# A change to a kernel

A Trainium2 kernel in raw Bass. Each change is traced through the code before it is run; then its result is given, and at the end why.

## The inputs

The reference program's inputs, by name, type and shape:

~~~text
x: float32 [8, 512, 512]
ctx_1024: float32 [8, 512, 512]
g_xattn: float32 [1]
g_ffn: float32 [1]
L0_xattn_Wq: float32 [512, 512]
L0_xattn_bq: float32 [512]
L0_xattn_Wk: float32 [512, 512]
L0_xattn_bk: float32 [512]
L0_xattn_Wv: float32 [512, 512]
L0_xattn_bv: float32 [512]
L0_xattn_Wo: float32 [512, 512]
L0_xattn_bo: float32 [512]
L0_xattn_w1: float32 [64, 3]
L0_xattn_b1: float32 [64]
L0_xattn_w2: float32 [64, 64]
L0_xattn_b2: float32 [64]
L0_xattn_w3: float32 [1, 64]
L0_xattn_b3: float32 [1]
L0_ffn_w1: float32 [2048, 512]
L0_ffn_w2: float32 [512, 2048]
~~~

## The kernel

This version passes the check below. Parts that the changes do not touch are left out, as marked.

~~~python
import math
from contextlib import ExitStack
import concourse.bass as bass
from concourse import mybir
F32 = mybir.dt.float32
F16 = mybir.dt.float16
F8 = mybir.dt.float8e4
ALU = mybir.AluOpType
ACT = mybir.ActivationFunctionType
AX = mybir.AxisListType
P = 128
B, S, D = 8, 512, 512
H, DK = 16, 32
HID = 2048
DH = 64
T = S // P
C = D // P
KC = HID // P
NB = HID // S
G4 = P // DK
EPS = 1e-5
WSCALE = 64.0
QSCALE = 1.0 / math.sqrt(DK)
LOG_T_MIN, LOG_T_MAX = math.log(0.1), math.log(10.0)
SHIFT = 3 * DK
MAGIC = float(3 * 2 ** 22 + 0x6600)
OFFSET = 1536.0
SETS = C * T
A_SETS = 40
A_DENSE = (2,) * (C + T) + (1,) * (T + C)
assert A_SETS + sum(A_DENSE) == H * T
LINKS_NORM, LINKS_W, LINKS_M, LINKS_F = 5 * C, 6, 11, 5 * T
SETUP_STEPS = G4 + 2 + 8
class Turn:
    def __init__(self, step, first):
        self.step, self.first = step, first
    def __add__(self, n):
        return Turn(self.step, self.first + n)
    def __sub__(self, n):
        return Turn(self.step, self.first - n)
    def __mul__(self, n):
        return Turn(self.step * n, self.first * n)
class Waits:
    def __init__(self, eng, stood):
        self.eng, self.stood, self.multiples, self.turn = eng, stood, {}, None
        self.value = eng.alloc_register("wait_value")
    def start_turn(self, turn):
        self.turn, self.fresh = turn, set()
    def wait_ge(self, semaphore, value):
        if not isinstance(value, Turn):
            self.eng.wait_ge(semaphore, value)
            return
        if value.step not in self.fresh:
            if value.step not in self.multiples:
                self.multiples[value.step] = self.eng.alloc_register(f"turn_times_{value.step}")
            self.eng.reg_mul(self.multiples[value.step], self.turn, value.step)
            self.fresh.add(value.step)
        self.eng.reg_add(self.value, self.multiples[value.step], value.first)
        self.eng.wait_ge(semaphore, self.value)
    def stand(self):
        if self.turn is not None and self.fresh:
            self.eng.sem_inc(self.stood, 1)
def bank_uses(has_s, has_p, has_b, has_a):
    def some(stage, count, present=True):
        return [(stage, k) for k in range(count)] if present else []
    uses = some("S", 2, has_s) + some("K", C, has_p) + some("V", T, has_p) + some("W", T, has_b)
    uses += some("X", T, has_p) + some("Q", C, has_p)[:2] + some("xq", T, has_b) + some("Q", C, has_p)[2:]
    if has_b:
        uses += some("up0", NB)
    uses += some("M", 2, has_a)
    if has_b:
        uses += some("up1", NB)
    if has_a:
        uses += [("M", 2)]
    for t in range(T):
        if has_b:
            uses += some(f"turn{t}", 2)
            if t > 0:
                uses += [(f"down{t - 1}", 0)]
            if t + 2 < T:
                uses += some(f"up{t + 2}", NB)
        if has_a and t == 0:
            uses += [("M", 3)]
    uses += some(f"down{T - 1}", 1, has_b)
    return {use: n for n, use in enumerate(uses)}
USES = {-1: bank_uses(False, True, False, False), 0: bank_uses(True, True, False, True),
        1: bank_uses(False, True, True, True), 7: bank_uses(False, False, True, True),
        8: bank_uses(False, False, True, False)}
USES_ALL = len(USES[1])
MM = 4
assert USES_ALL % MM == 0
UNUSED = -(len(USES[-1]) + len(USES[0])) % MM
STARTS = {-1: UNUSED, 0: UNUSED + len(USES[-1]), 1: UNUSED + len(USES[-1]) + len(USES[0])}
STARTS[7] = STARTS[1] + 6 * USES_ALL
STARTS[8] = STARTS[7] + len(USES[7])
def mm_use(i, stage, k=0):
    if isinstance(i, int) and not 1 <= i <= 6:
        n = STARTS[i] + USES[i][stage, k]
        return n % MM, n // MM
    n = STARTS[1] + USES[1][stage, k]
    return n % MM, (i - 1) * (USES_ALL // MM) + n // MM
def nth(b, per, k):
    return (b + 1) * per + k
class Chain:
    def __init__(self, waits, sem, per, b):
        self.waits, self.sem, self.per, self.base, self.n = waits, sem, per, nth(b, per, 0), 0
    def link(self, instruction):
        instruction.then_inc(self.sem, 1)
        self.n += 1
        self.waits.wait_ge(self.sem, self.base + self.n)
    def end(self):
        assert self.n == self.per, (self.n, self.per)
def iterations(eng, waits, body):
    body(-1, 1)
    body(0, 0)
    with eng.Fori(0, 3) as turn:
        waits.start_turn(turn)
        body(Turn(2, 1), 1)
        body(Turn(2, 2), 0)
    waits.turn = None
    body(7, 1)
    body(8, 0)
def stages(i):
    if isinstance(i, int):
        return 0 <= i < B, 1 <= i <= B, i + 1 < B
    return True, True, True
def flamingo_kernel(nc, x, ctxT, g_xattn, g_ffn, WqT, bq, WkT, bk, WvT, bv, WoT, bo,
                    w1T, b1, w2T, b2, w3T, b3, f1T, f2T, out):
    with ExitStack() as ctx:
        def sb(name, shape, dt=F32):
            return ctx.enter_context(nc.sbuf_tensor(name, shape, dt))
        def sem(name):
            return ctx.enter_context(nc.semaphore(name))
# ... lines 134 to 153 left out
        part_pos = region3[:, 0, :]
        part_neg = region3[:, 1, :]
# ... lines 156 to 178 left out
        w2s = sb("w2s", [DH, DH])
# ... lines 180 to 193 left out
        zinv = sb("zinv", [P, S // DK])
# ... lines 195 to 200 left out
        hid1 = sb("hid1", [DH, H])
        hid2 = sb("hid2", [DH, H])
# ... lines 203 to 215 left out
        def bank(name):
            return ctx.enter_context(nc.psum_tensor(name, [P, S], F32))
# ... lines 218 to 221 left out
        mm_ps = mm_own + b_ps
        oz_ps = [mm_own, [o_ps, z_ps]]
# ... lines 224 to 233 left out
        mm_full = [sem(f"mm_full{n}") for n in range(MM)]
        mm_free = [sem(f"mm_free{n}") for n in range(MM)]
        per = {}
        def per_batch(name, events):
            s = sem(name)
            per[name] = (s, events)
            return s
# ... lines 241 to 246 left out
        set_used = per_batch("set_used", SETS)
        o_norm = per_batch("o_norm", C)
        y_sum = per_batch("y_sum", C)
        y_hi = per_batch("y_hi", C)
        y_done = per_batch("y_done", C)
# ... lines 252 to 276 left out
        def slot_of(n):
            return (n % G4) * C + n // G4
        def dense_tiles(point):
            first = A_SETS + sum(A_DENSE[:point])
            return range(first, first + A_DENSE[point])
        def set_tiles(s):
            first = A_SETS * s // SETS
            return {g: first + g for g in range(A_SETS * (s + 1) // SETS - first)}
# ... lines 285 to 288 left out
            def at(b):
                return b if isinstance(b, int) else sp_waits.turn * b.step + b.first
            def load_x(b):
                if isinstance(b, int) and b == 1:
                    sp_waits.wait_ge(f_tern, 8)
                elif not (isinstance(b, int) and b == 0):
                    sp_waits.wait_ge(set_used, nth(b - 2, SETS, SETS))
                sp.dma_start(xin[:, :, :], x[at(b)].rearrange("(t p) d -> p t d", p=P)).then_inc(x_in, 16)
            def load_c(b, c):
                sp_waits.wait_ge(c_done, nth(b, C, c - 1))
                sp.dma_start(cin[:, c % 2, :], ctxT[at(b), c * P:(c + 1) * P, :]) \
                    .then_inc(c_in[c % 2], 16)
            def load_res(b):
                sp_waits.wait_ge(out_done, (b + 1) * 16 * T)
                sp.dma_start(xres[:, :, :], x[at(b)].rearrange("(t p) d -> p t d", p=P)).then_inc(res_in, 16)
            def stack(b, par):
                for stage, dst, s_in, first in ((stage_k, kst[par], kst_in, 0), (stage_q, qst[par], qst_in, C)):
                    sp_waits.wait_ge(qk_lo_done, nth(b, 2 * C, first + C))
                    for slot, part in enumerate((0, 0, 1) if first == 0 else (0, 1, 0)):
                        for g in range(G4):
                            sp.dma_start(dst[slot * DK:(slot + 1) * DK, g * C:(g + 1) * C, :],
                                         stage[g * DK:(g + 1) * DK, part, :, :]).then_inc(s_in, 16)
# ... lines 311 to 353 left out
            def load_w(n, wT):
                sp.dma_start(w_from[n].rearrange("p (c n) -> p c n", c=C),
                             wT.rearrange("(c p) n -> p c n", p=P)).then_inc(w_in[n], 16)
# ... lines 357 to 380 left out
        SMALL_LOADS = 12 * 16
        @block.gpsimd
        def _(pool):
# ... lines 384 to 400 left out
            def split_c(b, c):
                pool_waits.wait_ge(c_in[c % 2], b * (16 * C // 2) + 16 * (c // 2 + 1))
                pool_waits.stand()
                pool.tensor_copy(c_hi[:, c, :], cin[:, c % 2, :]).then_inc(c_half, 1)
                pool_waits.wait_ge(c_half, nth(b, C, c + 1))
                pool.tensor_tensor(c_lo[:, c, :], cin[:, c % 2, :], c_hi[:, c, :], ALU.subtract).then_inc(c_done, 1)
            def split_y(b, G):
                pool_waits.wait_ge(o_norm, nth(b, C, G + 1))
                pool.tensor_tensor(part_pos, part_pos, part_neg, ALU.add).then_inc(y_sum, 1)
                pool_waits.wait_ge(y_sum, nth(b, C, G + 1))
                pool_waits.stand()
                pool.tensor_copy(yT[:, 0, G, :], part_pos).then_inc(y_hi, 1)
                pool_waits.wait_ge(y_hi, nth(b, C, G + 1))
                pool.tensor_tensor(yT[:, 1, G, :], part_pos, yT[:, 0, G, :], ALU.subtract).then_inc(y_done, 1)
            def inverse_deviation(b, mv, mv_done, with_eps, rstd, done):
                pool_waits.wait_ge(mv_done, nth(b, 1, 1))
                pool_waits.stand()
                pool.tensor_scalar(rstd[:, :], mv[:, :, 1], EPS, None, ALU.add).then_inc(with_eps, 1)
                pool_waits.wait_ge(with_eps, nth(b, 1, 1))
                pool.tensor_tensor(rstd[:, :], rstd[:, :], neg_half[:, :], ALU.pow).then_inc(done, 1)
            def body(i, par):
# ... lines 422 to 428 left out
                    ins.then_inc(res_ready, 1)
                for s in range(SETS):
                    if has_b and s % T == 1 and s > 1:
                        split_y(i - 1, s // T - 1)
                    if has_p and s % T == 0:
                        split_c(i + 1, s // T)
                if has_b:
                    split_y(i - 1, C - 1)
                def split_qk(n):
                    pool_waits.wait_ge(qk_hi_done, nth(i + 1, 2 * C, n + 1))
                    stage = stage_k if n < C else stage_q
                    pool.tensor_tensor(stage[:, 1, n % C, :], qk32[:, n % 2, :], stage[:, 0, n % C, :],
                                       ALU.subtract).then_inc(qk_lo_done, 1)
                def split_x(t):
                    pool_waits.wait_ge(x_hi_done, nth(i + 1, T, t + 1))
                    pool.tensor_tensor(x_split[t][:, 1, :], xin[:, t, :], x_split[t][:, 0, :], ALU.subtract) \
                        .then_inc(x_lo_done, 1)
                if has_p:
                    for n in range(C):
                        split_qk(n)
                    inverse_deviation(i + 1, mv1, mv1_done, var1_eps, rstd1, rstd1_done)
                    for t in range(T):
                        split_x(t)
                if has_b:
                    inverse_deviation(i - 1, mv2, mv2_done, var2_eps, rstd2, rstd2_done)
                if has_p:
# ... lines 455 to 466 left out
        def _(act):
            act_waits = Waits(act, stood)
            def weight_hi(n, name):
                act_waits.wait_ge(w_in[name], 16)
                nc.scalar.activation(w_hi[name][:, :, :].rearrange("p c n -> p (c n)"), w_from[name],
                                     ACT.Copy, scale=WSCALE).then_inc(w_hi_done, 1)
# ... lines 473 to 478 left out
            def first_exp(b, k):
                n, t = k // T, k % T
                act_waits.wait_ge(a_max, nth(b, H * T, k + 1))
                act_waits.wait_ge(a_stat, nth(b, H * T, k - 1))
                nc.scalar.activation(etile[:, k % 2, :], a_ps[k % 2][:, :], ACT.Exp,
                                     bias=nmax[:, slot_of(n), t:t + 1], scale=1.0).then_inc(a_exp, 1)
            def second_exp(b, s, g):
                slot = slot_of(G4 * (s // T) + g)
                act_waits.wait_ge(b_full, nth(b, H * T, G4 * s + g + 1))
                if s == 0 and g == 0:
                    act_waits.wait_ge(inv2t_done, nth(b, 1, 1))
                if g == 0:
                    act_waits.wait_ge(set_used, nth(b, SETS, s - 1))
                nc.scalar.activation(probs[:, s % 2, g, :], b_ps[g % 2][:, :], ACT.Exp,
                                     scale=inv2t[:, slot:slot + 1]).then_inc(b_exp, 1)
            def body(i, par):
# ... lines 495 to 505 left out
                def tiles_a(point):
                    for k in dense_tiles(point) if has_a else ():
                        first_exp(i, k)
                def qk_out(n, stage):
                    kq = 1 if n < C else 0
                    bank_n, before = mm_use(i, stage, n % C)
                    act_waits.wait_ge(mm_full[bank_n], before + 1)
                    if n >= 2:
                        act_waits.wait_ge(qk_lo_done, nth(i + 1, 2 * C, n - 1))
                    nc.scalar.activation(qk32[:, n % 2, :], mm_ps[bank_n][:, :], ACT.Identity,
                                         bias=bqk[:, kq, n % C:n % C + 1],
                                         scale=(1.0 if kq else QSCALE) / WSCALE,
                                         accum_out=qksum[1 - par][:, kq * C + n % C:kq * C + n % C + 1]) \
                        .then_inc(mm_free[bank_n], 1)
# ... lines 520 to 541 left out
                for n in range(C):
# ... lines 543 to 545 left out
                    for t in range(1, T, 2) if has_b and n == 1 else ():
                        bank_n, before = mm_use(i, "xq", t)
                        act_waits.wait_ge(mm_full[bank_n], before + 1)
                        nc.scalar.activation(xqT[:, :, t * P:(t + 1) * P], mm_16[bank_n][:, 0:C, :], ACT.Copy,
                                             bias=-OFFSET).then_inc(mm_free[bank_n], 1)
                def mlp(n, hid):
                    bank_n, before = mm_use(i, "M", n + 1)
                    act_waits.wait_ge(mm_full[bank_n], before + 1)
                    nc.scalar.activation(hid[:, :], mm_ps[bank_n][0:DH, 0:H], ACT.Gelu,
                                         bias=b12[:, n:n + 1]).then_inc(mm_free[bank_n], 1)
                def gelus(t):
                    if t >= 2:
                        act_waits.wait_ge(hq_done, nth(i - 1, T, t - 1))
                    if t == 1 and has_p:
                        act_waits.wait_ge(qst_in, (i + 2) * 16 * 3 * G4)
                    for n in range(NB):
                        bank_n, before = mm_use(i, f"up{t}", n)
                        act_waits.wait_ge(mm_full[bank_n], before + 1)
                        nc.scalar.activation(hbuf[t % 2][:, n * S:(n + 1) * S], mm_ps[bank_n][:, :],
                                             ACT.Gelu, scale=xmax[:, 3, t:t + 1]).then_inc(mm_free[bank_n], 1)
                def hidden_out(t):
                    if t == 0 and has_p:
                        act_waits.wait_ge(qk_lo_done, nth(i + 1, 2 * C, 2 * C))
                    if t == 1 and has_p:
                        act_waits.wait_ge(kst_in, (i + 2) * 16 * 3 * G4)
                    bank_n, before = mm_use(i, f"turn{t}", 0)
                    act_waits.wait_ge(mm_full[bank_n], before + 1)
                    nc.scalar.activation(hT[t % 2][:, 0:KC // 2, :], mm_16[bank_n], ACT.Copy, bias=-OFFSET) \
                        .then_inc(mm_free[bank_n], 1)
                if has_b:
                    gelus(0)
                if has_a:
                    bank_n, before = mm_use(i, "M", 0)
                    act_waits.wait_ge(mm_full[bank_n], before + 1)
                    nc.scalar.activation(mrow[:, :], mm_ps[bank_n][0:H * T, 0:P], ACT.Copy) \
                        .then_inc(mm_free[bank_n], 1)
                    mlp(0, hid1)
                if has_b:
                    gelus(1)
                if has_a:
                    mlp(1, hid2)
                if has_b:
                    for t in range(T):
                        hidden_out(t)
                        if t + 2 < T:
                            gelus(t + 2)
                if has_a:
                    act_waits.wait_ge(logt_done, nth(i, 1, 1))
                    nc.scalar.activation(expt[:, :], logt[:, :], ACT.Exp, scale=-1.0).then_inc(expt_done, 1)
            iterations(act, act_waits, body)
        @block.vector
        def _(dve):
            dve_waits = Waits(dve, stood)
            vec = nc.vector
            dve_waits.wait_ge(ident_in, 7)
            for g in range(G4):
                vec.memset(qmask[g * DK:(g + 1) * DK, g:g + 1], 1.0).then_inc(setup_dve, 1)
            for p in range(2):
                vec.memset(kst[p][SHIFT:SHIFT + 1, :, :], 1.0).then_inc(setup_dve, 1)
            def weight_lo(n, name):
                dve_waits.wait_ge(w_hi_done, n + 1)
                vec.scalar_tensor_tensor(out=w_lo[name][:, :, :].rearrange("p c n -> p (c n)"),
                                         in0=w_from[name], scalar=WSCALE,
                                         in1=w_hi[name][:, :, :].rearrange("p c n -> p (c n)"),
                                         op0=ALU.mult, op1=ALU.subtract).then_inc(w_lo_done, 1)
# ... lines 611 to 613 left out
            dve_waits.wait_ge(small_in, SMALL_LOADS)
            vec.tensor_scalar(bqk[:, 0, :], bqk[:, 0, :], QSCALE, None, ALU.mult).then_inc(setup_dve, 1)
            for f, factor in enumerate((1.0 / (S * S), -1.0 / S, 1.0 / (S * (S - 1.0) * (S / 2) ** 2))):
                vec.tensor_scalar(w1r[:, f, :], w1r[:, f, :], factor, None, ALU.mult).then_inc(setup_dve, 1)
            vec.tensor_scalar(w3s[:, :], ones32[0:DH, :], w3c[:, 0:1], None, ALU.mult).then_inc(setup_dve, 1)
            dve_waits.wait_ge(setup_tanh, 1)
            vec.tensor_scalar(bo_row[:, :], bo_row[:, :], tg[:, 0:1], None, ALU.mult).then_inc(setup_dve, 1)
            vec.tensor_scalar(tg_w[:, :], tg[:, 0:1], 1.0 / WSCALE, None, ALU.mult).then_inc(setup_dve, 1)
            vec.tensor_scalar(tg[:, 1:2], tg[:, 1:2], 1.0 / 127.0, None, ALU.mult).then_inc(setup_dve, 1)
            weight_lo(2, "q")
            weight_lo(3, "o")
            def row_max(b, k):
                dve_waits.wait_ge(a_full, nth(b, H * T, k + 1))
                vec.tensor_reduce(nmax[:, slot_of(k // T), k % T:k % T + 1], a_ps[k % 2][:, :], AX.X, ALU.max,
                                  negate=True).then_inc(a_max, 1)
            def row_stat(b, k):
                dve_waits.wait_ge(a_exp, nth(b, H * T, k + 1))
                vec.bn_stats(stat[:, slot_of(k // T) * T + k % T, :], etile[:, k % 2, :]).then_inc(a_stat, 1)
            def tile_a(b, k):
                row_max(b, k)
                if k > 0:
                    row_stat(b, k - 1)
            def normalise(b, G):
                c = Chain(dve_waits, norm_link, LINKS_NORM, b)
                c.n = 5 * G
                dve_waits.wait_ge(set_used, nth(b, SETS, T * (G + 1)))
                dve_waits.wait_ge(y_done, nth(b, C, G))
                c.link(vec.transpose(part_neg, oz_ps[G % 2][1][:, :]))
                c.link(vec.tensor_scalar(zinv[:, :], part_neg.rearrange("p (j c) -> p j c", c=DK)[:, :, 0],
                                         1e-30, None, ALU.max))
                c.link(vec.reciprocal(zinv[:, :], zinv[:, :]))
                c.link(vec.transpose(part_neg, zinv[:, :].unsqueeze(2).broadcast_to([P, S // DK, DK])))
                c.link(vec.scalar_tensor_tensor(out=part_pos, in0=oz_ps[G % 2][0][:, :], scalar=0.0, in1=part_neg,
                                                op0=ALU.max, op1=ALU.mult))
                vec.scalar_tensor_tensor(out=part_neg, in0=oz_ps[G % 2][0][:, :], scalar=0.0, in1=part_neg,
                                         op0=ALU.min, op1=ALU.mult).then_inc(o_norm, 1)
            def features(b, par):
                c = Chain(dve_waits, m_link, LINKS_M, b)
                dve_waits.wait_ge(a_stat, nth(b, H * T, H * T))
                total, diff, square, inv = (mstep[:, k, :] for k in range(4))
                c.link(vec.tensor_tensor(total, stat[:, :, 1], stat[:, :, 4], ALU.add))
                c.link(vec.tensor_tensor(diff, stat[:, :, 1], stat[:, :, 4], ALU.subtract))
                c.link(vec.tensor_tensor(diff, diff, diff, ALU.mult))
                c.link(vec.tensor_tensor(square, stat[:, :, 2], stat[:, :, 5], ALU.add))
                c.link(vec.scalar_tensor_tensor(out=square, in0=diff, scalar=S / 4.0, in1=square,
                                                op0=ALU.mult, op1=ALU.add))
                c.link(vec.tensor_tensor(total, total, total, ALU.mult))
                c.link(vec.reciprocal(inv, total))
                c.link(vec.tensor_tensor(square, square, inv, ALU.mult))
                c.link(vec.tensor_tensor(qkprod[:, :], qksum[par][:, 0:C], qksum[par][:, C:2 * C], ALU.mult))
                c.link(vec.tensor_tensor(feat[:, 0, :].rearrange("p (g c) -> p g c", g=G4),
                                         qkprod[:, :].unsqueeze(1).broadcast_to([P, G4, C]),
                                         qmask[:, :].unsqueeze(2).broadcast_to([P, G4, C]), ALU.mult))
                c.link(vec.tensor_reduce(feat[:, 1, :], nmax[:, :, :], AX.X, ALU.add))
                vec.tensor_reduce(feat[:, 2, :], square.rearrange("p (h t) -> p h t", t=T), AX.X, ALU.add) \
                    .then_inc(feat_done, 1)
                c.end()
            def residual(i, t):
                if t == 0:
                    dve_waits.wait_ge(res_ready, nth(i - 1, 1, 1))
                bank_n, before = mm_use(i, "W", t)
                dve_waits.wait_ge(mm_full[bank_n], before + 1)
                vec.scalar_tensor_tensor(out=xres[:, t, :], in0=mm_ps[bank_n][:, :], scalar=tg_w[:, 0:1],
                                         in1=xres[:, t, :], op0=ALU.mult, op1=ALU.add) \
                    .then_inc(mm_free[bank_n], 1)
            def residual_stat(i, t):
                bank_n, before = mm_use(i, "W", t)
                dve_waits.wait_ge(mm_free[bank_n], before + 1)
                return vec.bn_stats(st6[:, t, :], xres[:, t, :])
            def norm_residual(b, c, has_p):
                dve_waits.wait_ge(mv2_done, nth(b, 1, 1))
                dve_waits.wait_ge(rstd2_done, nth(b, 1, 1))
                if has_p:
                    dve_waits.wait_ge(x_lo_done, nth(b + 2, T, T))
                for t in range(T):
                    ins = vec.tensor_scalar(xq[:, t, :], xres[:, t, :], mv2[:, t, 0:1], rstd2[:, t:t + 1],
                                            ALU.subtract, ALU.mult)
                c.link(ins)
            def quantise_x(b, c):
                c.link(vec.tensor_reduce(xmax[:, 0, :], xq[:, :, :], AX.X, ALU.max, apply_absolute_value=True))
                c.link(vec.tensor_scalar(xmax[:, 0, :], xmax[:, 0, :], EPS, None, ALU.max))
                vec.tensor_scalar(xmax[:, 3, :], xmax[:, 0, :], s1_127[:, 0:1], None, ALU.mult)
                c.link(vec.reciprocal(xmax[:, 1, :], xmax[:, 0, :]))
                c.link(vec.tensor_scalar(xmax[:, 2, :], xmax[:, 1, :], 127.0, None, ALU.mult))
                for t in range(T):
                    vec.tensor_scalar(xq[:, t, :], xq[:, t, :], xmax[:, 2, t:t + 1], MAGIC,
                                      ALU.mult, ALU.add).then_inc(xq_done, 1)
                c.end()
            def norm_x(i, t, has_b):
                b = i + 1
                if t == 0 and has_b:
                    dve_waits.wait_ge(y_done, nth(i - 1, C, C))
                vec.tensor_scalar(x_split[t][:, 0, :], xin[:, t, :], mv1[:, t, 0:1], rstd1[:, t:t + 1],
                                  ALU.subtract, ALU.mult)
                vec.tensor_scalar(xin[:, t, :], xin[:, t, :], mv1[:, t, 0:1], rstd1[:, t:t + 1],
                                  ALU.subtract, ALU.mult).then_inc(x_hi_done, 1)
            def stat_x(b):
                dve_waits.wait_ge(x_in, (b + 1) * 16)
                for t in range(T):
                    ins = vec.bn_stats(st6[:, t, :], xin[:, t, :])
                ins.then_inc(p_link, 1)
                dve_waits.wait_ge(p_link, nth(b, 1, 1))
                dve_waits.stand()
                for t in range(T):
                    ins = vec.bn_aggr(mv1[:, t, :], st6[:, t, :])
                ins.then_inc(mv1_done, 1)
            def qk_hi(i, stage_name, n):
                bank_n, before = mm_use(i, stage_name, n)
                dve_waits.wait_ge(mm_free[bank_n], before + 1)
                stage = stage_q if stage_name == "Q" else stage_k
                vec.tensor_copy(stage[:, 0, n, :], qk32[:, n % 2, :]).then_inc(qk_hi_done, 1)
            def temperature(i):
                bank_n, before = mm_use(i, "M", 3)
                dve_waits.wait_ge(mm_full[bank_n], before + 1)
                vec.tensor_scalar(logt[:, :], mm_ps[bank_n][:, 0:H], b3s[:, 0:1], LOG_T_MAX,
                                  ALU.add, ALU.min).then_inc(mm_free[bank_n], 1)
                dve_waits.wait_ge(mm_free[bank_n], before + 1)
                vec.tensor_scalar(logt[:, :], logt[:, :], LOG_T_MIN, None, ALU.max).then_inc(logt_done, 1)
            def turned_xq(i):
                for t in range(0, T, 2):
                    bank_n, before = mm_use(i, "xq", t)
                    dve_waits.wait_ge(mm_full[bank_n], before + 1)
                    vec.tensor_scalar(xqT[:, :, t * P:(t + 1) * P], mm_16[bank_n][:, 0:C, :], OFFSET, None,
                                      ALU.subtract).then_inc(mm_free[bank_n], 1)
            def quantise_h(i, t):
                b = i - 1
                c = Chain(dve_waits, f_link, LINKS_F, b)
                c.n = 5 * t
                for n in range(NB):
                    bank_n, before = mm_use(i, f"up{t}", n)
                    dve_waits.wait_ge(mm_free[bank_n], before + 1)
                    ins = vec.tensor_reduce(hmax[:, n:n + 1], hbuf[t % 2][:, n * S:(n + 1) * S], AX.X, ALU.max,
                             apply_absolute_value=True)
                c.link(ins)
                c.link(vec.tensor_reduce(hsc[:, 0:1], hmax[:, :], AX.X, ALU.max))
                c.link(vec.tensor_scalar(hsc[:, 1:2], hsc[:, 0:1], EPS, None, ALU.max))
                vec.tensor_scalar(out_scale[:, t:t + 1], hsc[:, 1:2], s2_127[:, 0:1], None, ALU.mult)
                c.link(vec.reciprocal(hsc[:, 2:3], hsc[:, 1:2]))
                c.link(vec.tensor_scalar(hsc[:, 3:4], hsc[:, 2:3], 127.0, None, ALU.mult))
                vec.tensor_scalar(hq, hbuf[t % 2], hsc[:, 3:4], MAGIC, ALU.mult, ALU.add).then_inc(hq_done, 1)
            def turned_h(i, t):
                bank_n, before = mm_use(i, f"turn{t}", 1)
                dve_waits.wait_ge(mm_full[bank_n], before + 1)
                vec.tensor_scalar(hT[t % 2][:, KC // 2:KC, :], mm_16[bank_n], OFFSET, None, ALU.subtract) \
                    .then_inc(mm_free[bank_n], 1)
            def result(i, t):
                bank_n, before = mm_use(i, f"down{t}")
                dve_waits.wait_ge(mm_full[bank_n], before + 1)
                vec.scalar_tensor_tensor(out=xres[:, t, :], in0=mm_ps[bank_n][:, :], scalar=out_scale[:, t:t + 1],
                                         in1=xres[:, t, :], op0=ALU.mult, op1=ALU.add) \
                    .then_inc(mm_free[bank_n], 1)
            def ternary_scales():
                dve_waits.wait_ge(f_abs, 8)
                vec.tensor_reduce(wsum[:, :], wabs[:, :, :], AX.X, ALU.add).then_inc(f_sum, 1)
                for n in range(2):
                    bank_n, before = mm_use(0, "S", n)
                    dve_waits.wait_ge(mm_full[bank_n], before + 1)
                    vec.tensor_scalar(wmean[:, n:n + 1], mm_ps[bank_n][:, 0:1], 1.0 / (HID * D), EPS,
                                      ALU.mult, ALU.max).then_inc(mm_free[bank_n], 1)
                for n in range(2):
                    bank_n, before = mm_use(0, "S", n)
                    dve_waits.wait_ge(mm_free[bank_n], before + 1)
                vec.tensor_scalar(whalf[:, 0, :], wmean[:, :], -0.5, None, ALU.mult)
                vec.tensor_scalar(s1_127[:, :], wmean[:, 0:1], 1.0 / 127.0, None, ALU.mult)
                vec.tensor_scalar(s2_127[:, :], wmean[:, 1:2], tg[:, 1:2], None, ALU.mult)
                vec.tensor_scalar(whalf[:, 1, :], wmean[:, :], 0.5, None, ALU.mult).then_inc(f_sum, 1)
                dve_waits.wait_ge(f_sum, 2)
            def make_ternary(n):
                dve_waits.wait_ge(f_in[n % 2], 16 * (5 + n // 2))
                w, k = wstage[:, n % 2, :], n // 4
                dst = f1[:, n, :] if n < 4 else f2[:, 4 * (n - 4):4 * (n - 3), :].rearrange("p k n -> p (k n)")
                vec.tensor_scalar(dst, w, whalf[:, 0, k:k + 1], None, ALU.is_lt, saturate=False) \
                    .then_inc(f_sum, 1)
                dve_waits.wait_ge(f_sum, 3 + n)
                vec.scalar_tensor_tensor(out=dst, in0=w, scalar=whalf[:, 1, k:k + 1], in1=dst,
                                         op0=ALU.is_gt, op1=ALU.subtract, saturate=False).then_inc(f_tern, 1)
            def body(i, par):
                has_a, has_b, has_p = stages(i)
                for s in range(SETS):
                    for g in range(G4):
                        if has_a and g in set_tiles(s):
                            tile_a(i, set_tiles(s)[g])
                        if has_b and g == 0 and s % T == 1 and s > 1:
                            normalise(i - 1, s // T - 1)
                    if isinstance(i, int) and i == 0:
                        if s == 9:
                            ternary_scales()
                        if s >= 10:
                            make_ternary(s - 10)
                if isinstance(i, int) and i == 0:
                    make_ternary(6)
                    make_ternary(7)
                def tiles_a(point):
                    for k in dense_tiles(point) if has_a else ():
                        tile_a(i, k)
                for n in range(C):
                    tiles_a(n)
                    if has_p:
                        qk_hi(i, "K", n)
                    if has_b and n == 0:
                        normalise(i - 1, C - 1)
                if has_p:
                    stat_x(i + 1)
                for t in range(T):
                    tiles_a(C + t)
                    if has_p:
                        if t == 1:
# ... lines 821 to 834 left out
                if has_b:
                    c.link(residual_stat(i, T - 1))
                    dve_waits.stand()
                    for t in range(T):
                        ins = vec.bn_aggr(mv2[:, t, :], st6[:, t, :])
# ... lines 840 to 848 left out
                        turned_xq(i)
                if has_a:
                    row_stat(i, H * T - 1)
                if has_a:
                    features(i, par)
                if has_b:
                    quantise_h(i, 0)
                for t in range(T):
                    if has_b:
                        turned_h(i, t)
                        if t + 1 < T:
                            quantise_h(i, t + 1)
                        if t > 0:
                            result(i, t - 1)
                    if has_a and t == 0:
                        temperature(i)
                if has_b:
                    result(i, T - 1)
                if has_a:
                    dve_waits.wait_ge(expt_done, nth(i, 1, 1))
                    vec.tensor_scalar(inv2t[:, :], expt[:, :], 0.5 / QSCALE, None, ALU.mult) \
# ... lines 870 to 872 left out
        def _(pe):
            pe_waits = Waits(pe, stood)
            mat = nc.tensor.matmul
            def take(i, stage, k=0):
                bank_n, before = mm_use(i, stage, k)
                if not (isinstance(before, int) and before == 0):
                    pe_waits.wait_ge(mm_free[bank_n], before)
                return bank_n
            def drained(i, stage, k=0):
                bank_n, before = mm_use(i, stage, k)
                pe_waits.wait_ge(mm_free[bank_n], before + 1)
            def split_product(bank_n, left, right, tiles=()):
                tiles = list(tiles)
                if tiles:
                    tiles.pop(0)()
                pairs = [(c, l, r) for c in range(C) for l, r in ((0, 0), (0, 1), (1, 0))]
                for c, l, r in pairs:
                    if tiles and (c, l, r) == pairs[len(pairs) // 2]:
                        tiles.pop(0)()
                    ins = mat(mm_ps[bank_n][:, :], left[l](c), right[r](c),
                              start=(c, l, r) == pairs[0], stop=(c, l, r) == pairs[-1])
                ins.then_inc(mm_full[bank_n], 1)
            def rested(i, has_p, banks):
                for k in range(MM):
                    if mm_ps[mm_use(i, "K" if has_p else "W", k)[0]] in banks:
                        take(i, "K" if has_p else "W", k)
            def score_a(b, par, k):
                slot, t = slot_of(k // T), k % T
                pe_waits.wait_ge(a_exp, nth(b, H * T, k - 1))
                mat(a_ps[k % 2][:, :], qst[par][0:SHIFT, slot, t * P:(t + 1) * P], kst[par][0:SHIFT, slot, :],
                    start=True, stop=True).then_inc(a_full, 1)
            def score_b(b, par, s, g):
                slot, k = slot_of(G4 * (s // T) + g), s % T
                pe_waits.wait_ge(b_exp, nth(b, H * T, G4 * s + g - 1))
                mat(b_ps[g % 2][:, :], kst[par][0:SHIFT + 1, slot, k * P:(k + 1) * P],
                    qst[par][0:SHIFT + 1, slot, :], start=True, stop=True).then_inc(b_full, 1)
# ... lines 909 to 921 left out
            def denominators(s):
                G, k = s // T, s % T
                for g in range(G4):
                    ins = mat(oz_ps[G % 2][1][g * DK:(g + 1) * DK, :], ones32[:, 0:DK], probs[:, s % 2, g, :],
                              start=k == 0, stop=k == T - 1)
                ins.then_inc(set_used, 1)
            def body(i, par):
# ... lines 929 to 955 left out
                def tiles_a(point):
                    return [lambda k=k: score_a(i, par, k) for k in dense_tiles(point)] if has_a else []
                def alone(tiles):
                    for tile in tiles:
                        tile()
# ... lines 961 to 1004 left out
                for n in range(C):
# ... lines 1006 to 1011 left out
                    if has_b and n == 1:
                        for t in range(T):
# ... lines 1014 to 1016 left out
                            for c in range(C):
                                ins = nc.tensor.transpose(mm_16[bank_n][:, c, :], low[:, c * P:(c + 1) * P],
                                                          ident16[:, :])
                            ins.then_inc(mm_full[bank_n], 1)
                def up(t):
                    for n in range(NB):
                        bank_n = take(i, f"up{t}", n)
                        pe_waits.stand()
                        for c in range(C):
                            ins = mat(mm_ps[bank_n][:, :], xqT[:, c, t * P:(t + 1) * P],
                                      f1[:, c, n * S:(n + 1) * S], start=c == 0, stop=c == C - 1)
                        ins.then_inc(mm_full[bank_n], 1)
                def turn(t):
                    pe_waits.wait_ge(hq_done, nth(i - 1, T, t + 1))
                    low = hq.bitcast(F16).rearrange("p (n r) -> p r n", r=2)[:, 0, :]
                    for r in range(2):
                        bank_n = take(i, f"turn{t}", r)
                        for c in range(KC // 2):
                            k = r * (KC // 2) + c
                            ins = nc.tensor.transpose(mm_16[bank_n][:, c, :], low[:, k * P:(k + 1) * P],
                                                      ident16[:, :])
                        ins.then_inc(mm_full[bank_n], 1)
                def down(t):
                    drained(i, f"turn{t}", 0)
                    drained(i, f"turn{t}", 1)
                    bank_n = take(i, f"down{t}")
                    pe_waits.stand()
                    for k in range(KC):
                        ins = mat(mm_ps[bank_n][:, :], hT[t % 2][:, k, :], f2[:, k, :], start=k == 0, stop=k == KC - 1)
                    ins.then_inc(mm_full[bank_n], 1)
                if has_b:
                    for t in range(T):
                        drained(i, "xq", t)
                    up(0)
                if has_a:
                    if isinstance(i, int) and i == 0:
                        pe_waits.wait_ge(setup_dve, SETUP_STEPS)
                    pe_waits.wait_ge(feat_done, nth(i, 1, 1))
                    bank_n = take(i, "M", 0)
                    pe_waits.stand()
                    nc.tensor.transpose(mm_ps[bank_n][0:H * T, 0:P], nmax[:, :, :].rearrange("p h t -> p (h t)"),
                                        ident32[:, :]).then_inc(mm_full[bank_n], 1)
                    bank_n = take(i, "M", 1)
                    for f in range(3):
                        ins = mat(mm_ps[bank_n][0:DH, 0:H], w1r[:, f, :], feat[:, f, :], start=f == 0, stop=f == 2)
                    ins.then_inc(mm_full[bank_n], 1)
                if has_b:
                    up(1)
                if has_a:
                    drained(i, "M", 1)
                    bank_n = take(i, "M", 2)
                    pe_waits.stand()
                    mat(mm_ps[bank_n][0:DH, 0:H], w2s[:, :], hid1[:, :], start=True, stop=True) \
                        .then_inc(mm_full[bank_n], 1)
                for t in range(T):
                    if has_b:
                        turn(t)
                        if t > 0:
                            down(t - 1)
                        if t + 2 < T:
                            up(t + 2)
                    if has_a and t == 0:
                        drained(i, "M", 2)
                        bank_n = take(i, "M", 3)
                        mat(mm_ps[bank_n][:, 0:H], w3s[:, :], hid2[:, :], start=True, stop=True) \
                            .then_inc(mm_full[bank_n], 1)
                if has_b:
                    down(T - 1)
            iterations(pe, pe_waits, body)
def kernel(x, ctx_1024, g_xattn, g_ffn, L0_xattn_Wq, L0_xattn_bq, L0_xattn_Wk, L0_xattn_bk, L0_xattn_Wv,
           L0_xattn_bv, L0_xattn_Wo, L0_xattn_bo, L0_xattn_w1, L0_xattn_b1, L0_xattn_w2, L0_xattn_b2,
# ... lines 1088 to 1091 left out
    def transposed(a):
        return np.ascontiguousarray(np.swapaxes(np.asarray(a), -1, -2))
# ... lines 1094 to 1107 left out
    aps = {n: nc.dram_tensor(f"in_{n}_dram", a.shape, mybir.dt.from_np(a.dtype), kind="ExternalInput").ap()
           for n, a in ins.items()}
    out = nc.dram_tensor("out_0_dram", (B, S, D), F32, kind="ExternalOutput").ap()
# ... lines 1111 to 1114 left out
~~~

## The check

Each version is built for the chip and then run in the instruction-level simulator with its race detector on. The run must end, and the outputs must be finite and agree with the reference within bounds. A version can fail by a data race, a semaphore race, a deadlock, NaN or inf, wrong values, a read of memory that it has not written, or a refusal by the build. The simulator fills memory that was never written with NaN and refuses most reads of bytes that still belong to an earlier tile.

## Change 1, to the kernel above

~~~diff
--- before.py
+++ after.py
@@ -65,13 +65,7 @@
         return [(stage, k) for k in range(count)] if present else []
     uses = some("S", 2, has_s) + some("K", C, has_p) + some("V", T, has_p) + some("W", T, has_b)
     uses += some("X", T, has_p) + some("Q", C, has_p)[:2] + some("xq", T, has_b) + some("Q", C, has_p)[2:]
-    if has_b:
-        uses += some("up0", NB)
-    uses += some("M", 2, has_a)
-    if has_b:
-        uses += some("up1", NB)
-    if has_a:
-        uses += [("M", 2)]
+    uses += some("up0", NB, has_b) + some("up1", NB, has_b) + some("M", 2, has_a)
     for t in range(T):
         if has_b:
             uses += some(f"turn{t}", 2)
@@ -79,8 +73,8 @@
                 uses += [(f"down{t - 1}", 0)]
             if t + 2 < T:
                 uses += some(f"up{t + 2}", NB)
-        if has_a and t == 0:
-            uses += [("M", 3)]
+        if has_a and t < 2:
+            uses += [("M", 2 + t)]
     uses += some(f"down{T - 1}", 1, has_b)
     return {use: n for n, use in enumerate(uses)}
 USES = {-1: bank_uses(False, True, False, False), 0: bank_uses(True, True, False, True),
@@ -432,8 +426,6 @@
                         split_y(i - 1, s // T - 1)
                     if has_p and s % T == 0:
                         split_c(i + 1, s // T)
-                if has_b:
-                    split_y(i - 1, C - 1)
                 def split_qk(n):
                     pool_waits.wait_ge(qk_hi_done, nth(i + 1, 2 * C, n + 1))
                     stage = stage_k if n < C else stage_q
@@ -443,9 +435,12 @@
                     pool_waits.wait_ge(x_hi_done, nth(i + 1, T, t + 1))
                     pool.tensor_tensor(x_split[t][:, 1, :], xin[:, t, :], x_split[t][:, 0, :], ALU.subtract) \
                         .then_inc(x_lo_done, 1)
+                for n in range(C):
+                    if has_p:
+                        split_qk(n)
+                    if has_b and n == 1:
+                        split_y(i - 1, C - 1)
                 if has_p:
-                    for n in range(C):
-                        split_qk(n)
                     inverse_deviation(i + 1, mv1, mv1_done, var1_eps, rstd1, rstd1_done)
                     for t in range(T):
                         split_x(t)
@@ -574,21 +569,20 @@
                         .then_inc(mm_free[bank_n], 1)
                 if has_b:
                     gelus(0)
+                    gelus(1)
                 if has_a:
                     bank_n, before = mm_use(i, "M", 0)
                     act_waits.wait_ge(mm_full[bank_n], before + 1)
                     nc.scalar.activation(mrow[:, :], mm_ps[bank_n][0:H * T, 0:P], ACT.Copy) \
                         .then_inc(mm_free[bank_n], 1)
                     mlp(0, hid1)
-                if has_b:
-                    gelus(1)
-                if has_a:
-                    mlp(1, hid2)
-                if has_b:
-                    for t in range(T):
+                for t in range(T):
+                    if has_b:
                         hidden_out(t)
                         if t + 2 < T:
                             gelus(t + 2)
+                    if has_a and t == 0:
+                        mlp(1, hid2)
                 if has_a:
                     act_waits.wait_ge(logt_done, nth(i, 1, 1))
                     nc.scalar.activation(expt[:, :], logt[:, :], ACT.Exp, scale=-1.0).then_inc(expt_done, 1)
@@ -633,20 +627,24 @@
                 row_max(b, k)
                 if k > 0:
                     row_stat(b, k - 1)
-            def normalise(b, G):
+            def normalise(b, G, part):
                 c = Chain(dve_waits, norm_link, LINKS_NORM, b)
-                c.n = 5 * G
-                dve_waits.wait_ge(set_used, nth(b, SETS, T * (G + 1)))
-                dve_waits.wait_ge(y_done, nth(b, C, G))
-                c.link(vec.transpose(part_neg, oz_ps[G % 2][1][:, :]))
-                c.link(vec.tensor_scalar(zinv[:, :], part_neg.rearrange("p (j c) -> p j c", c=DK)[:, :, 0],
-                                         1e-30, None, ALU.max))
-                c.link(vec.reciprocal(zinv[:, :], zinv[:, :]))
-                c.link(vec.transpose(part_neg, zinv[:, :].unsqueeze(2).broadcast_to([P, S // DK, DK])))
-                c.link(vec.scalar_tensor_tensor(out=part_pos, in0=oz_ps[G % 2][0][:, :], scalar=0.0, in1=part_neg,
-                                                op0=ALU.max, op1=ALU.mult))
-                vec.scalar_tensor_tensor(out=part_neg, in0=oz_ps[G % 2][0][:, :], scalar=0.0, in1=part_neg,
-                                         op0=ALU.min, op1=ALU.mult).then_inc(o_norm, 1)
+                c.n = 5 * G + (0, 3, 4)[part]
+                o, z = oz_ps[G % 2]
+                if part == 0:
+                    dve_waits.wait_ge(set_used, nth(b, SETS, T * (G + 1)))
+                    dve_waits.wait_ge(y_done, nth(b, C, G))
+                    c.link(vec.transpose(part_neg, z[:, :]))
+                    c.link(vec.tensor_scalar(zinv[:, :], part_neg.rearrange("p (j c) -> p j c", c=DK)[:, :, 0],
+                                             1e-30, None, ALU.max))
+                    c.link(vec.reciprocal(zinv[:, :], zinv[:, :]))
+                elif part == 1:
+                    c.link(vec.transpose(part_neg, zinv[:, :].unsqueeze(2).broadcast_to([P, S // DK, DK])))
+                else:
+                    c.link(vec.scalar_tensor_tensor(out=part_pos, in0=o[:, :], scalar=0.0, in1=part_neg,
+                                                    op0=ALU.max, op1=ALU.mult))
+                    vec.scalar_tensor_tensor(out=part_neg, in0=o[:, :], scalar=0.0, in1=part_neg,
+                                             op0=ALU.min, op1=ALU.mult).then_inc(o_norm, 1)
             def features(b, par):
                 c = Chain(dve_waits, m_link, LINKS_M, b)
                 dve_waits.wait_ge(a_stat, nth(b, H * T, H * T))
@@ -735,7 +733,7 @@
                     dve_waits.wait_ge(mm_full[bank_n], before + 1)
                     vec.tensor_scalar(xqT[:, :, t * P:(t + 1) * P], mm_16[bank_n][:, 0:C, :], OFFSET, None,
                                       ALU.subtract).then_inc(mm_free[bank_n], 1)
-            def quantise_h(i, t):
+            def scale_h(i, t):
                 b = i - 1
                 c = Chain(dve_waits, f_link, LINKS_F, b)
                 c.n = 5 * t
@@ -750,6 +748,11 @@
                 vec.tensor_scalar(out_scale[:, t:t + 1], hsc[:, 1:2], s2_127[:, 0:1], None, ALU.mult)
                 c.link(vec.reciprocal(hsc[:, 2:3], hsc[:, 1:2]))
                 c.link(vec.tensor_scalar(hsc[:, 3:4], hsc[:, 2:3], 127.0, None, ALU.mult))
+            def quantise_h(i, t):
+                b = i - 1
+                if t > 0:
+                    bank_n, before = mm_use(i, f"turn{t - 1}", 1)
+                    dve_waits.wait_ge(mm_full[bank_n], before + 1)
                 vec.tensor_scalar(hq, hbuf[t % 2], hsc[:, 3:4], MAGIC, ALU.mult, ALU.add).then_inc(hq_done, 1)
             def turned_h(i, t):
                 bank_n, before = mm_use(i, f"turn{t}", 1)
@@ -793,8 +796,8 @@
                     for g in range(G4):
                         if has_a and g in set_tiles(s):
                             tile_a(i, set_tiles(s)[g])
-                        if has_b and g == 0 and s % T == 1 and s > 1:
-                            normalise(i - 1, s // T - 1)
+                        if has_b and g < 3 and s % T == 1 and s > 1:
+                            normalise(i - 1, s // T - 1, g)
                     if isinstance(i, int) and i == 0:
                         if s == 9:
                             ternary_scales()
@@ -810,8 +813,8 @@
                     tiles_a(n)
                     if has_p:
                         qk_hi(i, "K", n)
-                    if has_b and n == 0:
-                        normalise(i - 1, C - 1)
+                    if has_b and n < 3:
+                        normalise(i - 1, C - 1, n)
                 if has_p:
                     stat_x(i + 1)
                 for t in range(T):
@@ -852,15 +855,17 @@
                 if has_a:
                     features(i, par)
                 if has_b:
+                    scale_h(i, 0)
                     quantise_h(i, 0)
                 for t in range(T):
                     if has_b:
+                        if t + 1 < T:
+                            scale_h(i, t + 1)
+                            quantise_h(i, t + 1)
                         turned_h(i, t)
-                        if t + 1 < T:
-                            quantise_h(i, t + 1)
                         if t > 0:
                             result(i, t - 1)
-                    if has_a and t == 0:
+                    if has_a and t == 1:
                         temperature(i)
                 if has_b:
                     result(i, T - 1)
@@ -1048,6 +1053,7 @@
                     for t in range(T):
                         drained(i, "xq", t)
                     up(0)
+                    up(1)
                 if has_a:
                     if isinstance(i, int) and i == 0:
                         pe_waits.wait_ge(setup_dve, SETUP_STEPS)
@@ -1060,14 +1066,6 @@
                     for f in range(3):
                         ins = mat(mm_ps[bank_n][0:DH, 0:H], w1r[:, f, :], feat[:, f, :], start=f == 0, stop=f == 2)
                     ins.then_inc(mm_full[bank_n], 1)
-                if has_b:
-                    up(1)
-                if has_a:
-                    drained(i, "M", 1)
-                    bank_n = take(i, "M", 2)
-                    pe_waits.stand()
-                    mat(mm_ps[bank_n][0:DH, 0:H], w2s[:, :], hid1[:, :], start=True, stop=True) \
-                        .then_inc(mm_full[bank_n], 1)
                 for t in range(T):
                     if has_b:
                         turn(t)
@@ -1076,6 +1074,12 @@
                         if t + 2 < T:
                             up(t + 2)
                     if has_a and t == 0:
+                        drained(i, "M", 1)
+                        bank_n = take(i, "M", 2)
+                        pe_waits.stand()
+                        mat(mm_ps[bank_n][0:DH, 0:H], w2s[:, :], hid1[:, :], start=True, stop=True) \
+                            .then_inc(mm_full[bank_n], 1)
+                    if has_a and t == 1:
                         drained(i, "M", 2)
                         bank_n = take(i, "M", 3)
                         mat(mm_ps[bank_n][:, 0:H], w3s[:, :], hid2[:, :], start=True, stop=True) \
~~~

### Trace

1. The hunks in order.
- `bank_uses`: the order becomes up0, up1, M0, M1, then per t turn, down, up(t+2), with M2 at t=0 and M3 at t=1. This touches ring banks, `mm_full` and `mm_free`.
- Pool: the last `split_y(i - 1, C - 1)` moves from before all `split_qk` to after `split_qk(1)`. It touches `part_pos`, `yT`, `y_done` and `qk_lo_done`.
- ACT: `gelus(1)` moves before M0, and `mlp(1, hid2)` moves to after `gelus(2)`.
- DVE: `normalise` is cut in three parts, run at g=0,1,2 or n=0,1,2. It touches `norm_link`, `zinv` and region3.
- DVE: `quantise_h` is cut into `scale_h` and `quantise_h` with a new `mm_full` wait, and both run before `turned_h(t)`. `temperature` moves to t=1.
- PE: `up(1)` follows `up(0)`. M2 goes to t=0 after `up(2)`, and M3 to t=1 after `up(3)`.

2. Do the ring numbers match PE's issue order? PE issues up0(4), up1(4), M0, M1, turn0(2), up2(4), M2, turn1(2), down0, up3(4), M3, turn2(2), down1, turn3(2), down2, down3. The list in `bank_uses` gives t=0: turn0, up2, M2; t=1: turn1, down0, up3, M3; then the same tail. With `has_a` only (i=0) it gives M0, M1, M2, M3, as PE does. With `has_b` only the M entries vanish on both sides. Four M uses remain, so `USES_ALL` and the `STARTS` values stay put, and `USES_ALL % MM == 0` still holds.

3. Does the ring deadlock in a full trip? Each use needs the use four before it freed.
- up1[n] needs up0[n], freed by `gelus(0)`. M0 and M1 need up1[0] and up1[1], from `gelus(1)`, which ACT now runs before it waits for M0. turn0 needs up1[2] and up1[3].
- up2[0..3] need M0 (the mrow copy), M1 (`mlp(0)`), turn0,0 (`hidden_out(0)`) and turn0,1 (`turned_h(0)`). Before `turned_h(0)`, DVE runs `scale_h(1)`, needing only `gelus(1)`, and `quantise_h(1)`, needing turn0,1 full. Neither needs up2.
- M2 needs up2[0]: `gelus(2)` waits `hq_done` for the first tile, given by `quantise_h(0)`. ACT then runs `mlp(1)`.
- turn1 takes up2[1], up2[2]; down0 takes up2[3]; up3[0..3] need M2, turn1,0, turn1,1 and down0. ACT order `mlp(1)`, `hidden_out(1)` serves the first two. DVE at t=1 does `scale_h(2)`, `quantise_h(2)` (turn1,1 full), `turned_h(1)`, `result(0)`, then `temperature`, so the last two come before it waits for M3.
- M3 needs up3[0] from `gelus(3)`, whose wait is the second `hq_done`, already given. turn2 and down1 need up3[1..3]; turn3,0 needs M3, freed by `temperature`; turn3,1 needs turn2,0; down2 needs turn2,1; down3 needs down1 from `result(1)`. No circle.

4. Is `hq` overwritten while PE transposes it? `quantise_h(1)` waits `mm_full` of `turn0` use 1. That increment sits on the last transpose of r=1, and the Trainium skill's TensorE page states that matmuls complete in program order, so r=0 has also ended. For t=3 the wait is turn2,1, likewise right. Across batches, `quantise_h(i,0)` follows the previous `turned_h(3)`, which waited turn3,1. Closed by `dve_waits.wait_ge(mm_full[bank_n], before + 1)`.

5. Is `hsc` overwritten too soon? `scale_h(1)` now follows `quantise_h(0)` without PE's round trip between. The first reduce goes to `hmax`, then `c.link(ins)` waits for a later DVE instruction than `quantise_h(0)`. VectorE is a strict FIFO, so by the time of the `hsc[:, 3:4]` write several linked instructions have completed after that reader. `hsc` reads within a tile are preceded by the last link. Link counts: hmax, hsc0, hsc1, reciprocal, times 127, five per tile, base 5t.

6. `hbuf` and `hT` reuse. `gelus(2)` writes `hbuf[0]` after `hq_done` 1, and `scale_h(0)` preceded that quantisation. `gelus(3)` waits `hq_done` 2. `gelus(1)` writes `hbuf[1]`, last read by the previous batch's `quantise_h(3)`, before turn3, which `hidden_out(3)` awaited. `hT[0]` is rewritten by `hidden_out(2)` after turn2, issued behind down0; its DVE half waits turn2,1. `hT[1]` has down1 before turn3. PE completion order covers them.

7. Could moving `gelus(1)` earlier close a circle through `qst_in`? It waits `(i + 2) * 16 * 3 * G4`, given by `stack`, whose q part needs all `qk_lo_done`, an output of the earlier phase. It does not itself need M0 or mrow. The place where SP issues mrow's transfer relative to `stack` is left out. If it came before `stack`, the new order would hang, since the mrow copy now follows `gelus(1)`. No printed line shows that order. The aliases of `hbuf[1]` are also unprinted; the waits that guard it moved along with it.

8. `normalise` parts. Counts: part 0 runs links 1 to 3, part 1 link 4, part 2 link 5, so `c.n` of 5G+0, 3, 4 fits `LINKS_NORM = 5 * C`. At s=5, 9, 13, g<3 covers all three parts whatever `set_tiles(s)` holds, here three tiles (s=5: first 12, next 15; s=9: 22 to 25; s=13: 32 to 35). `o_norm` still comes after the last read of o and z. The final G=3 reads `oz_ps[1]`, that is `o_ps, z_ps`, not ring banks, so K products in `mm_own` do not collide with the now longer read period.

9. Do the interleaved tiles and K copies deadlock with the delayed `o_norm`? At the end: `qk_out(2)` on ACT needs `qk_lo_done` 1, given by `split_qk(0)`, now ahead of `split_y`. DVE `qk_hi(K,2)` then runs, part 2 raises `o_norm`, and Pool, having passed `split_qk(1)` (needs only `qk_hi` 2), does `split_y`. `qk_out(3)` needs `qk_lo_done` 2, also already given. Had `split_y` stayed first, this would have hung; the move at `n == 1` closes it. With `has_p` false no `qk_hi` stands between the parts.

10. Does anything write region3 between the parts? `tile_a` writes `nmax` and `stat`. `norm_x` waits `y_done` C before its region. `qk_hi` of K0 and ACT's first `qk32` writes already lay ahead of `normalise` without a wait. Pool's low halves `stage[:, 1, 0..1]` are now written before `split_y`. The aliases of `stage_k` are left out, but the `kst_in` guard at `hidden_out(1)` indicates the feed-forward storage and not region3.

11. M path and semaphores. `hid1` is written by `mlp(0)`, drained as M1 before M2; `hid2` by `mlp(1)`, drained as M2 before M3. `logt_done` then `expt_done` follow at the end on both engines, without DVE waiting before `temperature`. In i=0, PE M3, ACT `mlp(1)` at t=0 and DVE at t=1 agree. Increments on each `mm_free` remain serialised by PE's `take`.

12. Weighing. No fault follows from the printed lines. The riskiest new access is the early `hq` write in `quantise_h(t+1)`, closed by its wait on turn t use 1. The riskiest wait is `gelus(1)` on `qst_in` ahead of mrow, which hangs only if unprinted SP order puts mrow first. The forecast is a pass.

Verdict before the run: it passes the check (chance of passing: 80 in 100).

### Result

The version passed the check.

## Why change 1 passed

A near version deadlocked:

~~~text
DeadlockException: Deadlock detected!
simulate(): machine quiescent with 24 timeline(s) still parked — deadlock:
  core 0 I-1698: parked on SemWait { wait: SyncWait { sync_type: semaphore, id: 161, ant_name: Some("qk_lo_done"), wait_mode: sem_ge_reg, wait_value: None, wait_reg: Some("Activation_wait_value") }, receive_overhead_ns: 8 }
  core 0 I-228: parked on SemWait { wait: SyncWait { sync_type: semaphore, id: 161, ant_name: Some("qk_lo_done"), wait_mode: sem_ge_reg, wait_value: None, wait_reg: Some("SP_wait_value") }, receive_overhead_ns: 0 }
[cut]
~~~

From that version to this one:

~~~diff
--- before.py
+++ after.py
@@ -427,6 +427,4 @@
                     if has_p and s % T == 0:
                         split_c(i + 1, s // T)
-                if has_b:
-                    split_y(i - 1, C - 1)
                 def split_qk(n):
                     pool_waits.wait_ge(qk_hi_done, nth(i + 1, 2 * C, n + 1))
@@ -438,7 +436,10 @@
                     pool.tensor_tensor(x_split[t][:, 1, :], xin[:, t, :], x_split[t][:, 0, :], ALU.subtract) \
                         .then_inc(x_lo_done, 1)
+                for n in range(C):
+                    if has_p:
+                        split_qk(n)
+                    if has_b and n == 1:
+                        split_y(i - 1, C - 1)
                 if has_p:
-                    for n in range(C):
-                        split_qk(n)
                     inverse_deviation(i + 1, mv1, mv1_done, var1_eps, rstd1, rstd1_done)
                     for t in range(T):
~~~

The delicate place is the last `normalise`, now run as parts at n = 0, 1 and 2. On the in-order vector queue, `qk_hi(i, "K", 2)` stands before part 2, which alone raises the last `o_norm`. That `qk_hi` waits for `mm_free` from `qk_out(2)`, and `qk_out(2)` waits on `qk_lo_done` at base + 1, which `split_qk(0)` gives.

The near version has `split_y(i - 1, C - 1)` ahead of every `split_qk`, and it waits for `o_norm` at C. The circle is part 2, `qk_hi` 2, `qk_out(2)`, `split_qk(0)`, `split_y`, part 2. The message shows Activation's I-1698 on `qk_lo_done`, through a register, as the waits inside `Fori` use. It is likely this `qk_out(2)`. SP's I-228 on the same semaphore is likely `stack`, a follower. The Pool and vector waits are cut from the message.

In the passing version `if has_b and n == 1:` puts `split_qk(0)` and `split_qk(1)` first. They need only the first two `qk_hi`, which precede part 2, and they supply the counts 1 and 2 that `qk_out(2)` and `qk_out(3)` await. The kernel before the change was safe because the whole `normalise` ran at `n == 0`. The rule comes from the code: its waits and each queue's order.

On a chip. No chip run of this version is shown, and a pass in the simulator leaves that open.

The trace in hindsight. The forecast was right. Step 9 decided it: it found the circle and said that with `split_y` first "this would have hung", which the near run bears out. One slip: step 2 says "With `has_a` only (i=0)", but `stages(0)` also gives `has_p`; only `has_b` is absent there, and the M order it reads is right. Step 10 rests on unprinted aliases and leaves out that the K1 and K2 high halves now also precede part 2. Step 7 left open the unprinted SP order around mrow. The pass settles both doubts for the simulator only. Step 12 ranked the `hq` write as the riskiest access, although the place where the near version broke is the `split_y` position of step 9.

To carry over. When a block that raises a semaphore is cut up and its last part moves behind other waits on an in-order queue, walk those waits back through every engine, and check that the consumer of that semaphore does not stand ahead of the instructions that feed them.
